# A change to a kernel

A Trainium2 kernel in raw Bass. Each change is traced through the code before it is run; then its result is given, and at the end why.

## The inputs

The reference program's inputs, by name, type and shape:

~~~text
L0_attn_x: float32 [16, 256, 256]
L0_attn_Wq: float32 [2048, 256]
L0_attn_Wk: float32 [512, 256]
L0_attn_Wv: float32 [512, 256]
L0_attn_Wo: float32 [256, 2048]
L0_attn_qn_w: float32 [128]
L0_attn_kn_w: float32 [128]
L0_ffn_gate_w: float32 [256, 768]
L0_ffn_up_w: float32 [256, 768]
L0_ffn_down_w: float32 [768, 256]
L0_ffn_gate_scale: float32 [768]
L0_ffn_up_scale: float32 [768]
L0_ffn_down_scale: float32 [256]
~~~

## The kernel

This version passes the check below. Parts that the changes do not touch are left out, as marked.

~~~python
from contextlib import ExitStack
import numpy as np
import concourse.bass as bass
from concourse import mybir
ALU = mybir.AluOpType
ACT = mybir.ActivationFunctionType
F32 = mybir.dt.float32
F32R = mybir.dt.float32r
BF16 = mybir.dt.bfloat16
I32 = mybir.dt.int32
P = 128
BATCH, T, D = 16, 256, 256
HEADS, KV, DH = 16, 4, 128
GROUP = HEADS // KV
WINDOW = 64
I = 768
KC = D // P
M = I // P
SUB = BATCH * T // P
QKV = (HEADS + 2 * KV) * DH
LN_EPS = 1e-5
RMS_EPS = 1e-6
MASKED = -1e30
# ... lines 24 to 26 left out
class Phase:
    def __init__(self, nc, stack, semaphores, prefix):
        self.nc, self.stack, self.semaphores, self.prefix = nc, stack, semaphores, prefix
    def sb(self, name, shape, dt):
        return self.stack.enter_context(self.nc.sbuf_tensor(self.prefix + name, shape, dt))
    def ps(self, name, shape=(P, 512), dt=F32):
        return self.stack.enter_context(self.nc.psum_tensor(self.prefix + name, list(shape), dt))
    def sem(self, name):
        return self.semaphores.enter_context(self.nc.semaphore(self.prefix + name))
def stand(eng):
    eng.nop(nofuse=True)
def product(pe, out, parts, start=True, stop=True):
    for n, (w, x) in enumerate(parts):
        last = pe.matmul(out, w, x, start=start and n == 0, stop=stop and n == len(parts) - 1,
                         skip_group_check=True)
    return last
def three(w_hi, w_lo, x_hi, x_lo):
    return [(w_hi, x_hi), (w_hi, x_lo), (w_lo, x_hi)]
def ffn_phase(nc, semaphores, keep, prefix, dram=None, out_dram=None):
    TILE = 512
    SUBS = TILE // P
    TILES = BATCH * T // TILE
    GU_AHEAD = 3
    SPLIT = 4
    CH = 512
    RAW = 4
    LOW_AT = {1: [3, 3, 4, 4, 5, 5], TILES - 2: [1, 3, 3, 4, 4, 5, 5], TILES - 1: [1, 2, 2, 3, 3, 4, 4]}
    assert sum(len(steps) for steps in LOW_AT.values()) == (KC * QKV + HEADS * D) // CH
    with ExitStack() as stack:
        ph = Phase(nc, stack, semaphores, prefix)
        w8 = ph.sb("w8", [P, M, 3 * D], F32R)
        stats = ph.sb("stats", [P, SUBS, 6], F32)
        mv = ph.sb("mv", [P, SUBS, 2], F32)
        var = ph.sb("var", [P, SUBS], F32)
        rstd = ph.sb("rstd", [P, SUBS], F32)
        nmr = ph.sb("nmr", [P, SUBS], F32)
        power = ph.sb("power", [P, SUBS], F32)
        y = ph.sb("y", [P, SUBS, D], F32)
        yt_hi = ph.sb("yt_hi", [P, 2, KC, TILE], F32R)
        yt_lo = ph.sb("yt_lo", [P, 2, KC, TILE], F32R)
# ... lines 67 to 72 left out
        if dram:
            raw = ph.sb("raw", [P, RAW, CH], F32)
            raw_loaded = [ph.sem(f"raw_loaded{k}") for k in range(RAW)]
            raw8, magic, q8, over, raw_scale, down_s, wrow, rope_raw = keep.early
            x_loaded = [ph.sem(f"x_loaded{t}") for t in range(TILES)]
            ffn_loaded = [ph.sem(f"ffn_loaded{m}") for m in range(M)]
            scales_loaded = ph.sem("scales_loaded")
            ident_loaded = ph.sem("ident_loaded")
            rope_loaded = ph.sem("rope_loaded")
            mask_loaded = ph.sem("mask_loaded")
            exponent = ph.sem("exponent")
            magic_ready = ph.sem("magic_ready")
            added = ph.sem("added")
            rounded = ph.sem("rounded")
            scaled_over = ph.sem("scaled_over")
            over_ready = ph.sem("over_ready")
            w8_kept = ph.sem("w8_kept")
            scales_ready = ph.sem("scales_ready")
            one_plus = ph.sem("one_plus")
            rope_ready = ph.sem("rope_ready")
            raw_hi = ph.sem("raw_hi")
            raw_split = ph.sem("raw_split")
        def chunks():
            wqkv = dram["wqkv_t"].rearrange("(k p) n -> p k n", p=P)
            wo = dram["wo_t"].rearrange("(h p) n -> p h n", p=P)
            found = []
            for k in range(KC):
                for c in range(QKV // CH):
                    at = slice(c * CH, (c + 1) * CH)
                    found.append((wqkv[:, k, at], keep.wqkv_hi[:, k, at], keep.wqkv_lo[:, k, at]))
            for c in range(HEADS * D // CH):
                at = slice(c * CH, (c + 1) * CH)
                heads = slice(c * CH // D, (c + 1) * CH // D)
                found.append((wo[:, heads, :], keep.wo_hi[:, at], keep.wo_lo[:, at]))
            return found
        gate = [ph.ps(f"gate{k}") for k in range(2)]
        up = [ph.ps(f"up{k}") for k in range(2)]
# ... lines 110 to 133 left out
        stored = ph.sem("stored")
        def wait(eng, sem, value):
            if not isinstance(value, int) or value > 0:
                eng.wait_ge(sem, value)
        def h_place(t, parity, m):
            return (parity * M + m) % SPLIT
        def chunks_of_step(t, m):
            if not dram or not isinstance(t, int):
                return []
            before = sum(len(steps) for tile, steps in LOW_AT.items() if tile < t)
            return [before + n for n, at in enumerate(LOW_AT.get(t, [])) if at == m]
        def pairs(eng, tile):
            tile(0, 0, 0, 2)
            tile(1, 1, 1, 2)
            with eng.Fori(1, TILES // 2 - 1) as pair:
                tile(2 * pair, 0, 2, 2)
                tile(2 * pair + 1, 1, 2, 2)
            tile(TILES - 2, 0, 2, 1)
            tile(TILES - 1, 1, 2, 0)
        def x_of(t):
            return keep.x[:, bass.ds(t * SUBS, SUBS), :]
        with nc.Block() as block:
            @block.tensor
            def _(pe):
                def turn_y(t):
                    pe.wait_ge(y_ready, SUBS * (t + 1))
                    wait(pe, yt_ready, KC * t)
                    for k in range(KC):
                        for s in range(SUBS):
                            last = pe.transpose(turn[k][:, s * P:(s + 1) * P], y[:, s, k * P:(k + 1) * P], keep.ident[:, :])
                        last.then_inc(turned, 1)
                def gate_up(t, parity, m):
                    step = t * M + m
                    if isinstance(t, int) and t == 0:
                        pe.wait_ge(w8_ready, m + 1 if dram else 2)
                    if m == 0:
                        pe.wait_ge(yt_ready, KC * (t + 1))
                    wait(pe, gate_used, step - 1)
                    for a, (bank, ready) in enumerate(((gate[m % 2], gate_ready), (up[m % 2], up_ready))):
                        if a:
                            wait(pe, h_ready, step - 1)
                        parts = []
                        for k in range(KC):
                            w = w8[:, m, a * D + k * P:a * D + (k + 1) * P]
                            parts += [(w, yt_hi[:, parity, k, :]), (w, yt_lo[:, parity, k, :])]
                        product(pe, bank[:, :], parts).then_inc(ready, 1)
                def down(t, parity, m):
                    step = t * M + m
                    pe.wait_ge(h_split, step + 1)
                    place = h_place(t, parity, m)
                    if m == 0:
                        wait(pe, acc_used, 2 * t)
                    w = w8[:, m, 2 * D:]
                    for s in range(SUBS):
                        at = slice(s * P, (s + 1) * P)
                        out = acc[s // 2][:, (s % 2) * D:(s % 2 + 1) * D]
                        last = product(pe, out, [(h_hi[:, place, at], w), (h_lo[:, place, at], w)],
                                       start=(m == 0 and s % 2 == 0), stop=(m == M - 1))
                    last.then_inc(down_done, 1)
                def tile(t, parity, before, after):
                    for m in range(M):
                        if m + GU_AHEAD < M:
                            gate_up(t, parity, m + GU_AHEAD)
                        elif after:
                            gate_up(t + 1, 1 - parity, m + GU_AHEAD - M)
                        down(t, parity, m)
                        if m == 0 and after:
                            turn_y(t + 1)
                if dram:
                    pe.wait_ge(ident_loaded, 16)
                turn_y(0)
                for m in range(GU_AHEAD):
                    gate_up(0, 0, m)
                pairs(pe, tile)
            @block.scalar
            def _(act):
                def normalise(t, subs):
                    act.wait_ge(nmr_ready, t + 1)
                    wait(act, turned, KC * t)
                    for s in subs:
                        act.activation(y[:, s, :], keep.x[:, bass.ds(t * SUBS + s, 1), :].rearrange("p a d -> p (a d)"), ACT.Identity,
                                       bias=nmr[:, s:s + 1], scale=rstd[:, s:s + 1]).then_inc(y_ready, 1)
                def yt_high(t, parity):
                    for k in range(KC):
                        act.wait_ge(turned, KC * t + k + 1)
                        if k == 0:
                            wait(act, up_ready, M * (t - 1))
                        act.activation(yt_hi[:, parity, k, :], turn[k][:, :], ACT.Copy).then_inc(yt_hi_ready, 1)
                def tanh(t, m):
                    step = t * M + m
                    act.wait_ge(gate_ready, step + 1)
                    wait(act, gate_used, step - 1)
                    act.activation(th[:, m % 2, :], gate[m % 2][:, :], ACT.Tanh, scale=keep.gate_half[:, m:m + 1]).then_inc(th_ready, 1)
                def tile(t, parity, before, after):
                    for m in range(M):
                        step = t * M + m
                        if m + 1 < M:
                            tanh(t, m + 1)
                        elif after:
                            tanh(t + 1, 0)
                        act.wait_ge(h_ready, step + 1)
                        wait(act, down_done, step - SPLIT + 1)
                        act.activation(h_hi[:, h_place(t, parity, m), :], h[:, m % 2, :], ACT.Copy).then_inc(h_hi_ready, 1)
                        first = dram and isinstance(t, int) and t == 0
                        if first and m >= M // 2:
                            for k in (2 * m - M, 2 * m - M + 1):
                                act.wait_ge(w8_ready, k + 1)
                                act.activation(keep.w8[:, k, :], w8[:, k, :].bitcast(F32), ACT.Copy).then_inc(w8_kept, 1)
                        for n in chunks_of_step(t, m + 1):
                            if n == 0:
                                act.wait_ge(w8_ready, M)
                                act.wait_ge(scales_ready, 3)
                                act.wait_ge(rope_ready, 8)
                            act.wait_ge(raw_loaded[n % RAW], 16 * (n // RAW + 1))
                            act.activation(chunks()[n][1], raw[:, n % RAW, :], ACT.Copy).then_inc(raw_hi, 1)
                        if m == 2 and after:
                            yt_high(t + 1, 1 - parity)
                        if first and m + GU_AHEAD < M:
                            overflow(m + GU_AHEAD)
                        if m in (4, 5) and after == 2:
                            normalise(t + 2, range(2 * (m - 4), 2 * (m - 3)))
                def overflow(m):
                    act.wait_ge(rounded, m + 1)
                    wait(act, w8_ready, m - 1)
                    act.activation(over[:, m % 2, :], q8[:, m % 2, :], ACT.Copy, scale=F8_OVER).then_inc(scaled_over, 1)
                    act.wait_ge(scaled_over, m + 1)
                    act.activation(over[:, m % 2, :], over[:, m % 2, :], ACT.Copy, scale=0.0).then_inc(over_ready, 1)
                if dram:
                    x_in = dram["x"].rearrange("b (t p) d -> p (b t) d", p=P)
                    def load_x(t):
                        act.dma_start(x_of(t), x_in[:, t * SUBS:(t + 1) * SUBS, :]).then_inc(x_loaded[t], 16)
                    load_x(0)
                    act.dma_start(keep.ident[:, :], dram["ident"]).then_inc(ident_loaded, 16)
                    act.dma_start(raw_scale[:, 0, :], dram["gate_s"]).then_inc(scales_loaded, 16)
                    act.dma_start(raw_scale[:, 1, :], dram["up_s"]).then_inc(scales_loaded, 16)
                    load_x(1)
                    act.dma_start(down_s[:, :], dram["down_s"].partition_broadcast(P)).then_inc(scales_loaded, 16)
                    act.dma_start(wrow[:, 0, :], dram["qn"].partition_broadcast(P)).then_inc(rope_loaded, 16)
                    act.dma_start(wrow[:, 1, :], dram["kn"].partition_broadcast(P)).then_inc(rope_loaded, 16)
                    act.dma_start(rope_raw[:, 0], dram["cos"].rearrange("(t p) d -> p t d", p=P)).then_inc(rope_loaded, 16)
                    act.dma_start(rope_raw[:, 1], dram["sin"].rearrange("(t p) d -> p t d", p=P)).then_inc(rope_loaded, 16)
                    act.dma_start(keep.mask[:, :], dram["mask"]).then_inc(mask_loaded, 16)
                    for t in range(2, TILES):
                        load_x(t)
                    normalise(0, range(SUBS))
                    overflow(0)
                    yt_high(0, 0)
                    overflow(1)
                    overflow(2)
                else:
                    act.activation(w8[:, 0:M // 2, :], keep.w8[:, 0:M // 2, :], ACT.Copy).then_inc(w8_ready, 1)
                    normalise(0, range(SUBS))
                    yt_high(0, 0)
                if dram:
                    act.wait_ge(scales_ready, 3)
                tanh(0, 0)
                normalise(1, range(SUBS))
                pairs(act, tile)
            @block.vector
            def _(dve):
                def statistics(t):
                    wait(dve, nmr_ready, t)
                    if dram and isinstance(t, int) and t < 4:
                        for part in range(t, t + 1 if t < 3 else TILES):
                            dve.wait_ge(x_loaded[part], 16)
                    for s in range(SUBS):
                        dve.bn_stats(stats[:, s, :], keep.x[:, bass.ds(t * SUBS + s, 1), :].rearrange("p a d -> p (a d)")).then_inc(stats_done, 1)
                    for s in range(SUBS):
                        dve.wait_ge(stats_done, SUBS * t + s + 1)
                        stand(dve)
                        dve.bn_aggr(mv[:, s, :], stats[:, s, :]).then_inc(mv_ready, 1)
                def yt_low(t, parity):
                    for k in range(KC):
                        dve.wait_ge(yt_hi_ready, KC * t + k + 1)
                        dve.tensor_tensor(yt_lo[:, parity, k, :], turn[k][:, :], yt_hi[:, parity, k, :].bitcast(F32), ALU.subtract).then_inc(yt_ready, 1)
                def scale_sums(t):
                    dve.wait_ge(down_done, M * (t + 1))
                    wait(dve, x_done, 2 * t)
                    for k in range(2):
                        scale = keep.down_half[:, None, :].broadcast_to([P, 2, D])
                        dve.tensor_tensor(scaled[:, k, :].rearrange("p (s d) -> p s d", d=D), acc[k][:, :].rearrange("p (s d) -> p s d", d=D),
                                          scale, ALU.mult).then_inc(acc_used, 1)
                def tile(t, parity, before, after):
                    for m in range(M):
                        step = t * M + m
                        dve.wait_ge(th_ready, step + 1)
                        dve.scalar_tensor_tensor(gated[:, m % 2, :], th[:, m % 2, :], 1.0, gate[m % 2][:, :], ALU.add, ALU.mult).then_inc(gate_used, 1)
                        dve.wait_ge(up_ready, step + 1)
                        dve.wait_ge(gate_used, step + 1)
                        wait(dve, h_split, step - 1)
                        dve.scalar_tensor_tensor(h[:, m % 2, :], up[m % 2][:, :], keep.gate_up[:, m:m + 1], gated[:, m % 2, :], ALU.mult, ALU.mult).then_inc(h_ready, 1)
                        if m == 1 and before:
                            scale_sums(t - 1)
                        if m == 2 and after:
                            yt_low(t + 1, 1 - parity)
                        if m == 0 and after == 2:
                            statistics(t + 2)
                        first = dram and isinstance(t, int) and t == 0
                        if first and m + GU_AHEAD < M:
                            round_weights(m + GU_AHEAD)
                        if dram and isinstance(t, int) and t == 1 and m == 0:
                            rope_tables()
                        for n in chunks_of_step(t, m):
                            hi, lo = chunks()[n][1:]
                            dve.wait_ge(raw_hi, n + 1)
                            dve.tensor_tensor(lo, raw[:, n % RAW, :], hi.bitcast(F32), ALU.subtract).then_inc(raw_split, 1)
                def round_weights(m):
                    w, mg, q = raw8[:, m, :], magic[:, m % 2, :], q8[:, m % 2, :]
                    dve.wait_ge(ffn_loaded[m], 16 * 3)
                    wait(dve, rounded, m - 1)
                    dve.tensor_scalar(mg.bitcast(I32), w.bitcast(I32), 0x7F800000, None, ALU.bitwise_and).then_inc(exponent, 1)
                    dve.wait_ge(exponent, m + 1)
                    dve.tensor_scalar(mg, mg, F8_MIN_NORMAL, F8_MAGIC, ALU.max, ALU.mult).then_inc(magic_ready, 1)
                    dve.wait_ge(magic_ready, m + 1)
                    dve.tensor_tensor(w, w, mg, ALU.add).then_inc(added, 1)
                    dve.wait_ge(added, m + 1)
                    wait(dve, w8_ready, m - 1)
                    dve.tensor_tensor(q, w, mg, ALU.subtract).then_inc(rounded, 1)
                def scale_tables():
                    dve.wait_ge(scales_loaded, 16 * 3)
                    dve.tensor_scalar(keep.gate_half[:, :], raw_scale[:, 0, :], 0.5, None, ALU.mult).then_inc(scales_ready, 1)
                    dve.scalar_tensor_tensor(keep.gate_up[:, :], raw_scale[:, 0, :], 0.5, raw_scale[:, 1, :], ALU.mult, ALU.mult).then_inc(scales_ready, 1)
                    dve.tensor_scalar(keep.down_half[:, :], down_s[:, :], 0.5, None, ALU.mult).then_inc(scales_ready, 1)
                def rope_tables():
                    dve.wait_ge(rope_loaded, 16 * 4)
                    dve.tensor_scalar(wrow[:, :, :], wrow[:, :, :], 1.0, None, ALU.add).then_inc(one_plus, 1)
                    dve.wait_ge(one_plus, 1)
                    for n in range(2):
                        w = wrow[:, n, :]
                        swapped = w.rearrange("p (s d) -> p s d", s=2)[:, ::-1, :]
                        for t in range(2):
                            dve.tensor_tensor(keep.rope[:, n, 0, t, :], rope_raw[:, 0, t, :], w, ALU.mult).then_inc(rope_ready, 1)
                            dve.tensor_tensor(keep.rope[:, n, 1, t, :].rearrange("p (s d) -> p s d", s=2),
                                              rope_raw[:, 1, t, :].rearrange("p (s d) -> p s d", s=2), swapped, ALU.mult).then_inc(rope_ready, 1)
                if dram:
                    statistics(0)
                    round_weights(0)
                    scale_tables()
                    round_weights(1)
                    yt_low(0, 0)
                    round_weights(2)
                    statistics(1)
                    dve.wait_ge(scales_ready, 3)
                else:
                    dve.tensor_copy(w8[:, M // 2:, :], keep.w8[:, M // 2:, :]).then_inc(w8_ready, 1)
                    statistics(0)
                    statistics(1)
                    yt_low(0, 0)
                pairs(dve, tile)
                scale_sums(TILES - 1)
            @block.gpsimd
            def _(pool):
                def rstd_of(t):
                    pool.wait_ge(mv_ready, SUBS * (t + 1))
                    wait(pool, y_ready, SUBS * t)
                    stand(pool)
                    pool.tensor_scalar(var[:, :], mv[:, :, 1], 1.0, LN_EPS, ALU.mult, ALU.add).then_inc(var_ready, 1)
                    pool.wait_ge(var_ready, t + 1)
                    pool.tensor_tensor(rstd[:, :], var[:, :], power[:, :], ALU.pow).then_inc(rstd_ready, 1)
                    pool.wait_ge(rstd_ready, t + 1)
                    pool.tensor_tensor(nmr[:, :], mv[:, :, 0], rstd[:, :], ALU.mult).then_inc(mr_ready, 1)
                    pool.wait_ge(mr_ready, t + 1)
                    stand(pool)
                    pool.tensor_scalar(nmr[:, :], nmr[:, :], -1.0, 1.0, ALU.mult, ALU.mult).then_inc(nmr_ready, 1)
                def finish_weights(m):
                    pool.wait_ge(over_ready, m + 1)
                    pool.tensor_tensor(w8[:, m, :], q8[:, m % 2, :], over[:, m % 2, :], ALU.add).then_inc(w8_ready, 1)
                def add_to_x(t, k):
                    pool.wait_ge(acc_used, 2 * t + k + 1)
                    at = keep.x[:, bass.ds(t * SUBS + 2 * k, 2), :].rearrange("p s d -> p (s d)")
                    pool.tensor_tensor(at, at, scaled[:, k, :], ALU.add).then_inc(x_done, 1)
                def tile(t, parity, before, after):
                    for m in range(M):
                        step = t * M + m
                        pool.wait_ge(h_hi_ready, step + 1)
                        place = h_place(t, parity, m)
                        pool.tensor_tensor(h_lo[:, place, :], h[:, m % 2, :], h_hi[:, place, :].bitcast(F32), ALU.subtract).then_inc(h_split, 1)
                        if dram and isinstance(t, int) and t == 0 and m + GU_AHEAD < M:
                            finish_weights(m + GU_AHEAD)
                        if m in (1, 2) and before:
                            add_to_x(t - 1, m - 1)
                        if m == 3 and after == 2:
                            rstd_of(t + 2)
                pool.memset(power[:, :], -0.5).then_inc(power_set, 1)
                pool.wait_ge(power_set, 1)
                rstd_of(0)
                if dram:
                    for m in range(GU_AHEAD):
                        finish_weights(m)
                rstd_of(1)
                pairs(pool, tile)
                add_to_x(TILES - 1, 0)
                add_to_x(TILES - 1, 1)
            @block.sync
            def _(sp):
                if dram:
                    gate_w = dram["gate_w"].rearrange("(k p) (m i) -> m p k i", p=P, i=P)
                    up_w = dram["up_w"].rearrange("(k p) (m i) -> m p k i", p=P, i=P)
                    down_w = dram["down_w"].rearrange("(m p) d -> m p d", p=P)
                    for m in range(M):
                        three_w = raw8[:, m, :].rearrange("p (a k i) -> p a k i", a=3, k=KC)
                        sp.dma_start(three_w[:, 0], gate_w[m]).then_inc(ffn_loaded[m], 16)
                        sp.dma_start(three_w[:, 1], up_w[m]).then_inc(ffn_loaded[m], 16)
                        sp.dma_start(raw8[:, m, 2 * D:], down_w[m]).then_inc(ffn_loaded[m], 16)
                    for n, (src, _hi, _lo) in enumerate(chunks()):
                        if n >= RAW:
                            sp.wait_ge(raw_split, n - RAW + 1)
                        place = raw[:, n % RAW, :]
                        if n >= KC * QKV // CH:
                            place = place.rearrange("p (h n) -> p h n", n=D)
                        sp.dma_start(place, src).then_inc(raw_loaded[n % RAW], 16)
                    sp.wait_ge(mask_loaded, 16)
                if out_dram is not None:
                    view = out_dram.rearrange("b (t p) d -> p (b t) d", p=P)
                    with sp.Fori(0, TILES) as t:
                        sp.wait_ge(x_done, 2 * t + 2)
                        sp.dma_start(view[:, bass.ds(t * SUBS, SUBS), :], x_of(t)).then_inc(stored, 16)
                    sp.wait_ge(stored, 16 * TILES)
RING = 7
def stages(b, g):
    if not isinstance(b, int):
        return True, True, True, True
    n, end = KV * b + g, KV * BATCH
    return n < end, n + 1 < end, 1 <= n <= end, n >= 2
def fills_of_batch(b):
    fills = []
    for g in range(KV if b < BATCH else 2):
        here, ahead, turns, sums = stages(b, g)
        two = [0, 1]
# ... lines 463 to 466 left out
        fills += [(what, g, part) for what, parts, used in order if used for part in parts]
    return fills
BEFORE = [("Y", KV - 2, 0), ("K", KV - 2, 0), ("K", KV - 2, 1)] + [(what, KV - 1, t) for what in "JTQ" for t in range(2)]
FIRST, STEADY, LAST, AFTER = (fills_of_batch(b) for b in (0, 1, BATCH - 1, BATCH))
assert len(STEADY) % RING == 0 and FIRST[-RING:] == STEADY[-RING:]
class Fills:
    def __init__(self, b):
        self.b = b
        at = b if isinstance(b, int) else 1
        steady = len(BEFORE) + len(FIRST)
        self.own = {-1: BEFORE, 0: FIRST, BATCH - 1: LAST, BATCH: AFTER}.get(at, STEADY)
        self.former = {-1: [], 0: BEFORE, BATCH: LAST}.get(at, STEADY)
        self.start = {-1: 0, 0: len(BEFORE), BATCH: steady + len(LAST)}.get(at, steady)
    def bank(self, what, g, part):
        return (self.start + self.own.index((what, g, part))) % RING
    def contents_before(self, what, g, part):
        n = self.own.index((what, g, part)) - RING
        if n >= 0:
            return self.own[n], self.b
        return (self.former[n], self.b - 1) if self.former else None
def attention_phase(nc, semaphores, keep):
    QB = T // P
    SPAN = [P, P + WINDOW]
    SPANS = sum(SPAN)
    BLOCKS = 3
    HW = GROUP * P
    K_AT, V_AT = HEADS * DH, (HEADS + KV) * DH
    with ExitStack() as stack:
        ph = Phase(nc, stack, semaphores, "a_")
# ... lines 496 to 581 left out
        out_used = ph.sem("out_used")
        def wait(eng, sem, value):
            if not isinstance(value, int) or value > 0:
                eng.wait_ge(sem, value)
        def batches(eng, slot):
            def batch(b):
                for g in range(KV):
                    slot(b, g)
            batch(0)
            with eng.Fori(1, BATCH - 1) as b:
                batch(b)
            batch(BATCH - 1)
            slot(BATCH, 0)
            slot(BATCH, 1)
        def x_sub(b, t):
            return keep.x[:, bass.ds(b * QB + t, 1), :].rearrange("p a d -> p (a d)")
        def by_head(ap):
            return ap.rearrange("p (h d) -> p h d", h=GROUP)
        def halves(ap):
            return ap.rearrange("p (h s d) -> p h s d", h=GROUP, s=2)
        with nc.Block() as block:
            @block.tensor
            def _(pe):
# ... lines 605 to 615 left out
                def begin(f, what, g, part):
                    before = f.contents_before(what, g, part)
                    if before:
                        (what0, g0, part0), b0 = before
                        pe.wait_ge(*readers[what0](b0, g0, part0))
                    return ring[f.bank(what, g, part)]
                def turn_y(f):
                    b = f.b + 1
                    bank = begin(f, "Y", KV - 2, 0)
                    pe.wait_ge(y_ready, QB * (b + 1))
                    for k in range(KC):
                        for t in range(QB):
                            last = pe.transpose(bank[:, k * T + t * P:k * T + (t + 1) * P], y[:, t, k * P:(k + 1) * P], keep.ident[:, :])
                    last.then_inc(y_turned, 1)
                def project(f, what, g, b, at, done, subs=range(QB)):
                    for t in subs:
                        bank = begin(f, what, g, t)
                        pe.wait_ge(yt_ready, b + 1)
                        parts = []
                        for k in range(KC):
                            tok = slice(t * P, (t + 1) * P)
                            parts += three(yt_hi[:, k, tok], yt_lo[:, k, tok], keep.wqkv_hi[:, k, at:at + HW], keep.wqkv_lo[:, k, at:at + HW])
                        product(pe, bank[:, :], parts).then_inc(done, 1)
                def turn_heads(bank, src, done):
                    for h in range(GROUP):
                        at = slice(h * P, (h + 1) * P)
                        last = pe.transpose(bank[:, at], src[:, at], keep.ident[:, :])
                    last.then_inc(done, 1)
                def turn_q(f, g, subs=range(QB)):
                    for t in subs:
                        bank = begin(f, "Q", g, t)
                        pe.wait_ge(q_added, QB * (KV * f.b + g + 1) + t + 1)
                        turn_heads(bank, q_cos[:, t, :], q_turned)
                def turn_k(f):
                    for t in range(QB):
                        bank = begin(f, "T", KV - 1, t)
                        pe.wait_ge(k_normed, QB * (f.b + 1) + t + 1)
                        turn_heads(bank, k_cos[:, t, :], k_turned)
# ... lines 654 to 666 left out
                def turn_probs(f, g, h):
                    bank = begin(f, "P", g, h)
                    pe.wait_ge(prob_ready, QB * (GROUP * (KV * f.b + g - 1) + h + 1))
                    for k in range(BLOCKS):
                        last = pe.transpose(bank[:, k * P:(k + 1) * P], prob[:, h, k * P:(k + 1) * P], keep.ident[:, :])
                    last.then_inc(p_turned, 1)
                def context(f, g):
                    n = KV * f.b + g - 2
                    v_at = slice((g - 2) % KV * DH, ((g - 2) % KV + 1) * DH)
                    pe.wait_ge(pt_ready, GROUP * (n + 1))
                    pe.wait_ge(v_ready, QB * (f.b + 1) if g >= 2 else QB * f.b)
                    for t in range(QB):
                        bank = begin(f, "C", g, t)
# ... lines 680 to 743 left out
            def _(act):
                def normalise(b):
                    act.wait_ge(nmr_ready, b + 1)
                    wait(act, y_turned, b)
                    for t in range(QB):
                        act.activation(y[:, t, :], x_sub(b, t), ACT.Identity, bias=nmr[:, t:t + 1], scale=rstd[:, t:t + 1]).then_inc(y_ready, 1)
                def squares_of(bank, t, ss, done):
                    for h in range(GROUP):
                        at = slice(h * P, (h + 1) * P)
                        act.activation(squares[:, t, at], bank[:, at], ACT.Square, accum_out=ss[:, t, h:h + 1]).then_inc(done, 1)
                def square_k(f):
                    b = f.b + 1
                    wait(act, k_rs_ready, b)
                    wait(act, q_squared, GROUP * QB * KV * b)
                    for t in range(QB):
                        act.wait_ge(k_sin_done, QB * b + t + 1)
                        squares_of(ring[f.bank("K", KV - 2, t)], t, k_ss, k_squared)
                def square_q(f, g, subs=range(QB)):
                    n = KV * f.b + g + 1
                    if 0 in subs:
                        wait(act, q_rs_ready, n)
                        wait(act, q_squared, GROUP * QB * n)
                        if g == KV - 1:
                            act.wait_ge(k_squared, GROUP * QB * (f.b + 2))
                    for t in subs:
                        act.wait_ge(q_sin_done, QB * n + t + 1)
                        squares_of(ring[f.bank("J", g, t)], t, q_ss, q_squared)
# ... lines 771 to 782 left out
                def high_y(f):
                    b = f.b + 1
                    act.wait_ge(y_turned, b + 1)
                    wait(act, q_projected, QB * KV * b)
                    act.activation(yt_hi[:, :, :], ring[f.bank("Y", KV - 2, 0)][:, :].rearrange("p (k t) -> p k t", k=KC), ACT.Copy).then_inc(yt_hi_ready, 1)
                def high_k(f):
                    b = f.b + 1
                    wait(act, scored, GROUP * KV * b)
                    for t in range(QB):
                        act.wait_ge(k_turned, QB * b + t + 1)
                        act.activation(kt_hi[:, :, t * P:(t + 1) * P], by_head(ring[f.bank("T", KV - 1, t)][:, :]), ACT.Copy).then_inc(kt_hi_ready, 1)
                def high_v(f):
                    wait(act, ctx_summed, QB * KV * f.b)
                    for t in range(QB):
                        act.wait_ge(v_projected, QB * f.b + t + 1)
                        act.activation(v_hi[:, t, :], ring[f.bank("V", 1, t)][:, :], ACT.Copy).then_inc(v_hi_ready, 1)
                def high_q(f, g, subs=range(QB)):
                    n = KV * f.b + g + 1
                    wait(act, scored, GROUP * n)
                    for t in subs:
                        act.wait_ge(q_turned, QB * n + t + 1)
                        act.activation(qt_hi[:, t, :], ring[f.bank("Q", g, t)][:, :], ACT.Copy).then_inc(qt_hi_ready, 1)
                def high_p(f, g, h):
                    n = KV * f.b + g - 1
                    act.wait_ge(p_turned, GROUP * n + h + 1)
                    wait(act, ctx_summed, QB * n)
                    act.activation(pt_hi[:, :, h * P:(h + 1) * P],
                                   ring[f.bank("P", g, h)][:, 0:BLOCKS * P].rearrange("p (k q) -> p k q", k=BLOCKS), ACT.Copy).then_inc(pt_hi_ready, 1)
                def high_c(f, g):
                    n = KV * f.b + g - 2
                    for t in range(QB):
                        act.wait_ge(ctx_summed, QB * n + t + 1)
                        wait(act, projected, QB * (n - 1) + t + 1)
                        act.activation(ctx_hi[:, t, :], ring[f.bank("C", g, t)][:, :], ACT.Copy).then_inc(ctx_hi_ready, 1)
# ... lines 817 to 856 left out
            def _(dve):
                def statistics(b):
                    wait(dve, nmr_ready, b)
                    for t in range(QB):
                        dve.bn_stats(stats[:, t, :], x_sub(b, t)).then_inc(stats_done, 1)
                    for t in range(QB):
                        dve.wait_ge(stats_done, QB * b + t + 1)
                        stand(dve)
                        dve.bn_aggr(mv[:, t, :], stats[:, t, :]).then_inc(mv_ready, 1)
                def rope(bank, table, t, by_cos, by_sin, cos_done, sin_done):
                    cos = keep.rope[:, table, 0, t, :]
                    sin = keep.rope[:, table, 1, t, :].rearrange("p (s d) -> p s d", s=2)
                    dve.tensor_tensor(by_head(by_cos[:, t, :]), by_head(bank[:, :]), cos[:, None, :].broadcast_to([P, GROUP, P]), ALU.mult).then_inc(cos_done, 1)
                    dve.tensor_tensor(halves(by_sin[:, t, :]), halves(bank[:, :])[:, :, ::-1, :],
                                      sin[:, None, :, :].broadcast_to([P, GROUP, 2, P // 2]), ALU.mult).then_inc(sin_done, 1)
                def rope_k(f):
                    b = f.b + 1
                    for t in range(QB):
                        dve.wait_ge(k_projected, QB * b + t + 1)
                        wait(dve, k_turned, QB * (b - 1) + t + 1)
                        rope(ring[f.bank("K", KV - 2, t)], 1, t, k_cos, k_sin, k_cos_done, k_sin_done)
                def rope_q(f, g, t):
                    n = KV * f.b + g + 1
                    dve.wait_ge(q_projected, QB * n + t + 1)
                    wait(dve, q_turned, QB * (n - 1) + t + 1)
                    rope(ring[f.bank("J", g, t)], 0, t, q_cos, q_sin, q_cos_done, q_sin_done)
# ... lines 883 to 898 left out
                def invert_totals(n, heads):
                    for h in heads:
                        dve.wait_ge(exp_done, QB * (GROUP * n + h + 1))
                        wait(dve, prob_ready, QB * (GROUP * (n - 1) + h + 1))
                        dve.reciprocal(inverse[:, h, :], total[:, h, :]).then_inc(inverse_ready, 1)
                def low(dst, hi, src, done):
                    dve.tensor_tensor(dst, src, hi.bitcast(F32), ALU.subtract).then_inc(done, 1)
                def low_y(f):
                    dve.wait_ge(yt_hi_ready, f.b + 2)
                    low(yt_lo[:, :, :], yt_hi[:, :, :], ring[f.bank("Y", KV - 2, 0)][:, :].rearrange("p (k t) -> p k t", k=KC), yt_ready)
                def low_k(f):
                    for t in range(QB):
                        at = slice(t * P, (t + 1) * P)
                        dve.wait_ge(kt_hi_ready, QB * (f.b + 1) + t + 1)
                        low(kt_lo[:, :, at], kt_hi[:, :, at], by_head(ring[f.bank("T", KV - 1, t)][:, :]), kt_ready)
                def low_v(f):
                    for t in range(QB):
                        dve.wait_ge(v_hi_ready, QB * f.b + t + 1)
                        low(v_lo[:, t, :], v_hi[:, t, :], ring[f.bank("V", 1, t)][:, :], v_ready)
                def low_q(f, g, subs=range(QB)):
                    n = KV * f.b + g + 1
                    for t in subs:
                        dve.wait_ge(qt_hi_ready, QB * n + t + 1)
                        low(qt_lo[:, t, :], qt_hi[:, t, :], ring[f.bank("Q", g, t)][:, :], qt_ready)
                def low_p(f, g, h):
                    at = slice(h * P, (h + 1) * P)
                    dve.wait_ge(pt_hi_ready, GROUP * (KV * f.b + g - 1) + h + 1)
                    low(pt_lo[:, :, at], pt_hi[:, :, at], ring[f.bank("P", g, h)][:, 0:BLOCKS * P].rearrange("p (k q) -> p k q", k=BLOCKS), pt_ready)
                def low_c(f, g):
                    n = KV * f.b + g - 2
                    for t in range(QB):
                        dve.wait_ge(ctx_hi_ready, QB * n + t + 1)
                        low(ctx_lo[:, t, :], ctx_hi[:, t, :], ring[f.bank("C", g, t)][:, :], ctx_ready)
                def add_output(b):
                    dve.wait_ge(projected, QB * KV * (b + 1))
                    at = keep.x[:, bass.ds(b * QB, QB), :].rearrange("p t d -> p (t d)")
                    dve.tensor_tensor(at, out[:, :], at, ALU.add).then_inc(out_used, 1)
# ... lines 936 to 985 left out
                def rstd_of(b):
                    pool.wait_ge(mv_ready, QB * (b + 1))
                    wait(pool, y_ready, QB * b)
                    stand(pool)
                    pool.tensor_scalar(var[:, :], mv[:, :, 1], 1.0, LN_EPS, ALU.mult, ALU.add).then_inc(var_ready, 1)
                    pool.wait_ge(var_ready, b + 1)
                    pool.tensor_tensor(rstd[:, :], var[:, :], power[:, 0, 0:QB], ALU.pow).then_inc(rstd_ready, 1)
                    pool.wait_ge(rstd_ready, b + 1)
                    pool.tensor_tensor(nmr[:, :], mv[:, :, 0], rstd[:, :], ALU.mult).then_inc(mr_ready, 1)
                    pool.wait_ge(mr_ready, b + 1)
                    stand(pool)
                    pool.tensor_scalar(nmr[:, :], nmr[:, :], -1.0, 1.0, ALU.mult, ALU.mult).then_inc(nmr_ready, 1)
                def add_k(b, t):
                    pool.wait_ge(k_sin_done, QB * b + t + 1)
                    pool.tensor_tensor(k_cos[:, t, :], k_cos[:, t, :], k_sin[:, t, :], ALU.add).then_inc(k_added, 1)
                def rs_of_k(b):
                    pool.wait_ge(k_squared, GROUP * QB * (b + 1))
                    stand(pool)
                    pool.tensor_scalar(k_ms[:, :, :], k_ss[:, :, :], 1.0 / DH, RMS_EPS, ALU.mult, ALU.add).then_inc(k_ms_ready, 1)
                    pool.wait_ge(k_ms_ready, b + 1)
                    pool.tensor_tensor(k_rs[:, :, :], k_ms[:, :, :], power[:, :, :], ALU.pow).then_inc(k_rs_ready, 1)
                def scale_k(b, t):
                    pool.wait_ge(k_rs_ready, b + 1)
                    pool.wait_ge(k_added, QB * b + t + 1)
                    pool.tensor_tensor(by_head(k_cos[:, t, :]), by_head(k_cos[:, t, :]), k_rs[:, t, :, None].broadcast_to([P, KV, DH]), ALU.mult).then_inc(k_normed, 1)
                def add_q(n, t):
                    pool.wait_ge(q_sin_done, QB * n + t + 1)
                    pool.tensor_tensor(q_cos[:, t, :], q_cos[:, t, :], q_sin[:, t, :], ALU.add).then_inc(q_added, 1)
                def norm_q(n, parity):
                    pool.wait_ge(q_squared, GROUP * QB * (n + 1))
                    stand(pool)
                    pool.tensor_scalar(q_ms[:, :, :], q_ss[:, :, :], 1.0, DH * RMS_EPS, ALU.mult, ALU.add).then_inc(q_ms_ready, 1)
                    pool.wait_ge(q_ms_ready, n + 1)
                    wait(pool, exp_done, QB * GROUP * (n - 1))
                    pool.tensor_tensor(q_rs[:, parity, :, :], q_ms[:, :, :], power[:, :, :], ALU.pow).then_inc(q_rs_ready, 1)
                def scale_probs(n, heads):
                    for h in heads:
                        pool.wait_ge(inverse_ready, GROUP * n + h + 1)
                        stand(pool)
                        for t in range(QB):
                            to = BLOCKS * P if t else P
                            at = prob[:, h, to - SPAN[t]:to]
                            pool.tensor_scalar(at, at, inverse[:, h, t:t + 1], 1.0, ALU.mult, ALU.mult).then_inc(prob_ready, 1)
# ... lines 1029 to 1065 left out
class Kept:
    def __init__(self, nc, stack):
        def sb(name, shape, dt):
            return stack.enter_context(nc.sbuf_tensor(name, shape, dt))
        self.x = sb("x", [P, SUB, D], F32)
        with ExitStack() as early:
            self.early = [early.enter_context(nc.sbuf_tensor(name, shape, F32)) for name, shape in (
# ... lines 1073 to 1084 left out
        self.mask = sb("mask", [P, 2 * P + WINDOW], F32)
def build(nc, dram, out):
    with ExitStack() as stack:
        keep = Kept(nc, stack)
        ffn_phase(nc, stack, keep, "f_", dram=dram)
        attention_phase(nc, stack, keep)
        ffn_phase(nc, stack, keep, "g_", out_dram=out)
# ... lines 1092 to 1094 left out
    cos, sin = np.cos(freqs), np.sin(freqs)
# ... lines 1096 to 1103 left out
def kernel(L0_attn_x, L0_attn_Wq, L0_attn_Wk, L0_attn_Wv, L0_attn_Wo, L0_attn_qn_w, L0_attn_kn_w,
# ... lines 1105 to 1117 left out
    arrays, dram = {}, {}
    for name, a in given.items():
        a = np.ascontiguousarray(a)
        arrays[f"in_{name}"] = a
        dram[name] = nc.dram_tensor(f"in_{name}", a.shape, mybir.dt.from_np(a.dtype), kind="ExternalInput").ap()
    out = nc.dram_tensor("out", (BATCH, T, D), F32, kind="ExternalOutput").ap()
# ... lines 1124 to 1126 left out
~~~

## The check

Each version is built for the chip and then run in the instruction-level simulator with its race detector on. The run must end, and the outputs must be finite and agree with the reference within bounds. A version can fail by a data race, a semaphore race, a deadlock, NaN or inf, wrong values, a read of memory that it has not written, or a refusal by the build. The simulator fills memory that was never written with NaN and refuses most reads of bytes that still belong to an earlier tile.

## Change 1, to the kernel above

~~~diff
--- before.py
+++ after.py
@@ -152,6 +152,9 @@
             tile(TILES - 1, 1, 2, 0)
         def x_of(t):
             return keep.x[:, bass.ds(t * SUBS, SUBS), :]
+        def load_x(eng, t):
+            x_in = dram["x"].rearrange("b (t p) d -> p (b t) d", p=P)
+            eng.dma_start(x_of(t), x_in[:, t * SUBS:(t + 1) * SUBS, :]).then_inc(x_loaded[t], 16)
         with nc.Block() as block:
             @block.tensor
             def _(pe):
@@ -259,22 +262,11 @@
                     act.wait_ge(scaled_over, m + 1)
                     act.activation(over[:, m % 2, :], over[:, m % 2, :], ACT.Copy, scale=0.0).then_inc(over_ready, 1)
                 if dram:
-                    x_in = dram["x"].rearrange("b (t p) d -> p (b t) d", p=P)
-                    def load_x(t):
-                        act.dma_start(x_of(t), x_in[:, t * SUBS:(t + 1) * SUBS, :]).then_inc(x_loaded[t], 16)
-                    load_x(0)
+                    load_x(act, 0)
                     act.dma_start(keep.ident[:, :], dram["ident"]).then_inc(ident_loaded, 16)
                     act.dma_start(raw_scale[:, 0, :], dram["gate_s"]).then_inc(scales_loaded, 16)
                     act.dma_start(raw_scale[:, 1, :], dram["up_s"]).then_inc(scales_loaded, 16)
-                    load_x(1)
-                    act.dma_start(down_s[:, :], dram["down_s"].partition_broadcast(P)).then_inc(scales_loaded, 16)
-                    act.dma_start(wrow[:, 0, :], dram["qn"].partition_broadcast(P)).then_inc(rope_loaded, 16)
-                    act.dma_start(wrow[:, 1, :], dram["kn"].partition_broadcast(P)).then_inc(rope_loaded, 16)
-                    act.dma_start(rope_raw[:, 0], dram["cos"].rearrange("(t p) d -> p t d", p=P)).then_inc(rope_loaded, 16)
-                    act.dma_start(rope_raw[:, 1], dram["sin"].rearrange("(t p) d -> p t d", p=P)).then_inc(rope_loaded, 16)
-                    act.dma_start(keep.mask[:, :], dram["mask"]).then_inc(mask_loaded, 16)
-                    for t in range(2, TILES):
-                        load_x(t)
+                    load_x(act, 1)
                     normalise(0, range(SUBS))
                     overflow(0)
                     yt_high(0, 0)
@@ -285,7 +277,7 @@
                     normalise(0, range(SUBS))
                     yt_high(0, 0)
                 if dram:
-                    act.wait_ge(scales_ready, 3)
+                    act.wait_ge(scales_ready, 2)
                 tanh(0, 0)
                 normalise(1, range(SUBS))
                 pairs(act, tile)
@@ -308,6 +300,8 @@
                         dve.tensor_tensor(yt_lo[:, parity, k, :], turn[k][:, :], yt_hi[:, parity, k, :].bitcast(F32), ALU.subtract).then_inc(yt_ready, 1)
                 def scale_sums(t):
                     dve.wait_ge(down_done, M * (t + 1))
+                    if dram and isinstance(t, int) and t == 0:
+                        dve.wait_ge(scales_ready, 3)
                     wait(dve, x_done, 2 * t)
                     for k in range(2):
                         scale = keep.down_half[:, None, :].broadcast_to([P, 2, D])
@@ -350,11 +344,12 @@
                     wait(dve, w8_ready, m - 1)
                     dve.tensor_tensor(q, w, mg, ALU.subtract).then_inc(rounded, 1)
                 def scale_tables():
-                    dve.wait_ge(scales_loaded, 16 * 3)
+                    dve.wait_ge(scales_loaded, 16 * 2)
                     dve.tensor_scalar(keep.gate_half[:, :], raw_scale[:, 0, :], 0.5, None, ALU.mult).then_inc(scales_ready, 1)
                     dve.scalar_tensor_tensor(keep.gate_up[:, :], raw_scale[:, 0, :], 0.5, raw_scale[:, 1, :], ALU.mult, ALU.mult).then_inc(scales_ready, 1)
+                def rope_tables():
+                    dve.wait_ge(scales_loaded, 16 * 3)
                     dve.tensor_scalar(keep.down_half[:, :], down_s[:, :], 0.5, None, ALU.mult).then_inc(scales_ready, 1)
-                def rope_tables():
                     dve.wait_ge(rope_loaded, 16 * 4)
                     dve.tensor_scalar(wrow[:, :, :], wrow[:, :, :], 1.0, None, ALU.add).then_inc(one_plus, 1)
                     dve.wait_ge(one_plus, 1)
@@ -373,7 +368,7 @@
                     yt_low(0, 0)
                     round_weights(2)
                     statistics(1)
-                    dve.wait_ge(scales_ready, 3)
+                    dve.wait_ge(scales_ready, 2)
                 else:
                     dve.tensor_copy(w8[:, M // 2:, :], keep.w8[:, M // 2:, :]).then_inc(w8_ready, 1)
                     statistics(0)
@@ -435,6 +430,16 @@
                         sp.dma_start(three_w[:, 0], gate_w[m]).then_inc(ffn_loaded[m], 16)
                         sp.dma_start(three_w[:, 1], up_w[m]).then_inc(ffn_loaded[m], 16)
                         sp.dma_start(raw8[:, m, 2 * D:], down_w[m]).then_inc(ffn_loaded[m], 16)
+                        if m == GU_AHEAD:
+                            sp.dma_start(down_s[:, :], dram["down_s"].partition_broadcast(P)).then_inc(scales_loaded, 16)
+                            load_x(sp, 2)
+                    for t in range(3, TILES):
+                        load_x(sp, t)
+                    sp.dma_start(wrow[:, 0, :], dram["qn"].partition_broadcast(P)).then_inc(rope_loaded, 16)
+                    sp.dma_start(wrow[:, 1, :], dram["kn"].partition_broadcast(P)).then_inc(rope_loaded, 16)
+                    sp.dma_start(rope_raw[:, 0], dram["cos"].rearrange("(t p) d -> p t d", p=P)).then_inc(rope_loaded, 16)
+                    sp.dma_start(rope_raw[:, 1], dram["sin"].rearrange("(t p) d -> p t d", p=P)).then_inc(rope_loaded, 16)
+                    sp.dma_start(keep.mask[:, :], dram["mask"]).then_inc(mask_loaded, 16)
                     for n, (src, _hi, _lo) in enumerate(chunks()):
                         if n >= RAW:
                             sp.wait_ge(raw_split, n - RAW + 1)
~~~

### Trace

1. Hunks in the diff's order.
 - a) `load_x(eng, t)` becomes a function of `ffn_phase`; it touches `keep.x` and `x_loaded[t]`.
 - b) The ACT prologue keeps the loads of x 0, ident, `gate_s`, `up_s` and x 1. It loses `down_s`, `qn`, `kn`, cos, sin, mask and x 2 to 15.
 - c) ACT's wait on `scales_ready` before `tanh(0, 0)` goes from 3 to 2.
 - d) `scale_sums(0)` gains `dve.wait_ge(scales_ready, 3)`.
 - e) `scale_tables` waits for `scales_loaded` 32 instead of 48, and writes only `gate_half` and `gate_up`.
 - f) `rope_tables` waits for `scales_loaded` 48 and writes `keep.down_half`.
 - g) DVE's wait before `pairs` goes from 3 to 2.
 - h) SP issues `down_s` and x 2 after weight slice m = 3, then x 3 to 15, the four rope loads and the mask after slice 5, all ahead of the chunks.

2. Names and shapes. `x_loaded` exists only under `if dram:`, and `load_x` is called only from `if dram:` branches, so the `g_` phase never evaluates it. TILES = 4096 / 512 = 8, not 16, so the moved x loads are tiles 2 to 7. `x_of(t)` is the same slice [128, 4, 256]. ACT issues tiles 0 and 1; SP issues tile 2 and then 3 to 7. Each tile is loaded exactly once, on its own semaphore, with 16. The operands are ordinary copies from HBM to SBUF, and SP is an issuing engine for these as ACT was.

3. Who reads x, and after what? `statistics(0)` waits for `x_loaded[0]`, `statistics(1)` for `x_loaded[1]`, and `statistics(2)`, at t = 0, m = 0, for `x_loaded[2]`. `statistics(3)`, at t = 1, m = 0, loops over parts 3 to 7. `normalise` and `add_to_x` follow through `mv_ready`, `nmr_ready` and the later chain. Every x wait is for the full 16 of one DMA, which covers all of its bytes.

4. Could SP be stuck before it issues the new loads? The six weight slices carry no wait. At m = 3 SP has issued 12 weight DMAs, then issues `down_s` and x 2. Slices 4 and 5, x 3 to 7, the rope loads and the mask follow, still without a wait. The first SP wait is `raw_split` >= 1 at n = 4, after all of them. DVE can therefore always receive `rope_loaded` 64 and `scales_loaded` 48. No cycle forms here.

5. `scales_ready` has three increments, all on DVE: 1 and 2 in `scale_tables`, 3 in `rope_tables`. ACT's wait for 2 before `tanh(0, 0)` covers `gate_half` (increment 1). DVE's wait for 2 before `pairs` covers `gate_up`, its operand in `h`. The third increment comes later on the same engine, so value 2 cannot be made without the first two. These lowered counts hold.

6. Is `down_half` ready for `scale_sums(0)`? That call stands in tile t = 1 at m = 1. `rope_tables()` runs in t = 1, m = 0, one iteration earlier on DVE. The added wait for 3 then covers the completion of the write, which matters because the DRAIN is not a fence for a read on the same engine. `scale_sums(1)` and later calls come after it on the same queue. In the `g_` phase `dram` is absent and `down_half` is already written.

7. Is the early storage of `down_s` reused too soon? The aliasing lines inside `Kept` are left out. The printed guard stands at chunk 0: `act.wait_ge(scales_ready, 3)` and `act.wait_ge(rope_ready, 8)`, reached at t = 1, m = 2 on ACT (`chunks_of_step(t, m + 1)` with 3). The moved `down_s` read completes before increment 3, so that guard still covers it. The `keep.w8` writes at t = 0, m >= 3 precede that point; whether they share bytes with `down_s` is not printed, and nothing is concluded from it.

8. Now the lowered DMA wait. The increments on `scales_loaded` are `gate_s` (+16, ACT), `up_s` (+16, ACT) and `down_s` (+16, now SP). The total stays 48, while `scale_tables` now runs `dve.wait_ge(scales_loaded, 16 * 2)`. Does 32 mean that `gate_s` and `up_s` have landed? It would if `down_s` were held back until after this wait.

9. Search for such an order. SP reaches `down_s` at m = 3 after 12 `sp.dma_start` lines and no wait. DVE reaches `scale_tables` after `statistics(0)` and `round_weights(0)`, which wait for `x_loaded[0]` and `ffn_loaded[0]` 48. Neither makes SP wait for DVE. ACT issues the two scale loads without signalling SP. So the `down_s` increments are concurrent with the wait.

10. By hand: `gate_s` full 16, `down_s` full 16 and `up_s` 0 gives 32, and the wait passes. Mixed sums also reach it, such as 16 + 10 + 6. The Trainium skill's DMA page states that two DMAs in flight on one semaphore can meet a count before the intended one has landed, since each of the up to 16 engines adds its own 1 and HWDGE posts the unused 16 − k at once. Completion is not FIFO even on one issuing engine, and here two engines issue.

11. What follows it? `gate_up` reads `raw_scale[:, 1, :]` and `gate_half` reads `raw_scale[:, 0, :]`, either possibly still unlanded. That would be a data race. The fault in the wait itself, that different increments can satisfy 32, exists whatever the timing. Before the change the wait for 48 needed all three, so no choice of increments existed.

12. Other DMA counts: `rope_loaded` 64 is the total of four, `scales_loaded` 48 in `rope_tables` is the total of three, `mask_loaded` 16 and `ident_loaded` 16 are single, and each `ffn_loaded[m]` 48 is a total. These close. The only partial wait on a semaphore shared by unordered DMAs is the 32.

13. Weighing: x loads, table order, SP progress and `scales_ready` all hold. The fault is `dve.wait_ge(scales_loaded, 16 * 2)`, which three unordered DMAs on two queues can meet. It is met in the prologue, before the dependent reads of `raw_scale`, so a semaphore race is expected ahead of the data race it could cause. The forecast is failure by a semaphore race.

Verdict before the run: it fails with a semaphore race (chance of passing: 6 in 100).

### Result

The version failed with a semaphore race.

~~~text
SemaphoreRace: DVE (I-1413) waits for semaphore $118 f_scales_loaded >= 32, which can be met by Activation (I-876) (incremented it to 16), Activation (I-877) (incremented it to 32) and also by Activation (I-877) (incremented it to 32), SP (I-2292) (incremented it to 48): on hardware the wait may pass after either.
~~~

## Trying a fix

Steps 8 to 10 found it: the DVE wait for `f_scales_loaded` 32 can be met by Activation I-876 and I-877, or with a share from SP I-2292, which is `down_s`. A repair must remove `down_s` from that count; `rope_loaded` suits, since `rope_tables` alone reads `down_s`.

~~~diff
--- before.py
+++ after.py
@@ -349,7 +349,6 @@
                     dve.scalar_tensor_tensor(keep.gate_up[:, :], raw_scale[:, 0, :], 0.5, raw_scale[:, 1, :], ALU.mult, ALU.mult).then_inc(scales_ready, 1)
                 def rope_tables():
-                    dve.wait_ge(scales_loaded, 16 * 3)
+                    dve.wait_ge(rope_loaded, 16 * 5)
                     dve.tensor_scalar(keep.down_half[:, :], down_s[:, :], 0.5, None, ALU.mult).then_inc(scales_ready, 1)
-                    dve.wait_ge(rope_loaded, 16 * 4)
                     dve.tensor_scalar(wrow[:, :, :], wrow[:, :, :], 1.0, None, ALU.add).then_inc(one_plus, 1)
                     dve.wait_ge(one_plus, 1)
@@ -432,5 +431,5 @@
                         sp.dma_start(raw8[:, m, 2 * D:], down_w[m]).then_inc(ffn_loaded[m], 16)
                         if m == GU_AHEAD:
-                            sp.dma_start(down_s[:, :], dram["down_s"].partition_broadcast(P)).then_inc(scales_loaded, 16)
+                            sp.dma_start(down_s[:, :], dram["down_s"].partition_broadcast(P)).then_inc(rope_loaded, 16)
                             load_x(sp, 2)
                     for t in range(3, TILES):
~~~

`scales_loaded` now totals 32 from `gate_s` and `up_s`, so its wait needs both in full. `rope_loaded` totals 80 from `down_s`, `qn`, `kn`, cos and sin, and the single wait for 80 precedes every read of them. SP issues all its five without a wait, so no deadlock arises, and no semaphore is added. The remaining risk is a hidden fault from the later loads or from storage sharing inside the unprinted lines of `Kept`. Chance of passing: 90 in 100.

The patched version passed the check.

The run confirms that the patched version passes the check; it was not run on a chip. The patch cures the fault: `scales_loaded` totals 32 and `rope_loaded` 80, and each is awaited in full. It keeps the moved loads. It gives up the chance to compute `down_half` before `qn`, `kn`, cos and sin have landed. A semaphore of its own for `down_s` would keep that. The text before the patch says that a repair must remove `down_s` from the count, which is too strict: holding back the issue of `down_s` on SP until DVE has passed the wait for 32 would also satisfy the rule. No run tested the other hunks alone.

## Why change 1 failed

The deciding rule is that a wait for part of a semaphore's total is safe against an uncounted increment that could help to meet it in place of a counted one, or of a share of it, only if that increment is ordered after the wait or after the counted ones. The simulator's message applies it, and the Trainium skill's page on DMA gives its hardware ground. Before the change, the wait for `16 * 3` was the full total, which protected all three table instructions of `scale_tables`. A chip could be harmed too: it could build the scale tables from stale bytes. That outcome is not run.

The trace in hindsight. Steps 8 to 10 decided it, and they hold. The hand case in step 10 lets `gate_s` and `down_s` meet the count; the message's second alternative pairs `up_s` (I-877, the second of ACT's two increments) with `down_s`, by the same cause.

Step 1 is false in "x 2 to 15" and "x 3 to 15": `TILES` is 4096 / 512 = 8, so the loads are 2 to 7 and 3 to 7, as step 2 corrected.

Step 7 left the sharing of early storage open because lines of `Kept` are not printed. The patched version keeps the moved loads and passes, so the checker finds no fault there in that version. The data race of step 11 is not run; the patched version removes its cause.

To carry over. When a wait is lowered to part of a semaphore's total because one DMA is moved to another queue, check whether the moved DMA still increments that semaphore and whether anything holds it back until after the wait.
